# A change to a kernel

A Trainium2 kernel in Tile for eight cores. Each change is traced through the code before it is run; then its result is given, and at the end why.

## The inputs

From the reference program:

~~~python
kernel_name = 'mk_vit_tower_d1_tok_img1024_r4_2f1231'
~~~

The reference program's inputs, by name, type and shape, before any split over the cores:

~~~text
x: bfloat16 [16, 3, 96, 96]
L0_tok_W: bfloat16 [256, 768]
L0_tok_b: bfloat16 [256]
L0_tok_cls_token: bfloat16 [1, 1, 256]
L0_tok_pos_embedding: bfloat16 [1, 37, 256]
L0_attn_Wq: bfloat16 [256, 1024]
L0_attn_Wk: bfloat16 [256, 512]
L0_attn_Wv: bfloat16 [256, 512]
L0_attn_Wo: bfloat16 [1024, 256]
L0_ffn_shared_up: bfloat16 [2, 128, 256]
L0_ffn_shared_down: bfloat16 [2, 256, 128]
L0_ffn_routed_up: bfloat16 [16, 128, 256]
L0_ffn_routed_down: bfloat16 [16, 256, 128]
L0_ffn_router_w: bfloat16 [16, 256]
~~~

## The kernel

This version passes the check below.

~~~python
import numpy as np
import ml_dtypes
from concourse import mybir
BF = mybir.dt.bfloat16
F32 = mybir.dt.float32
AF = mybir.ActivationFunctionType
ALU = mybir.AluOpType
AX = mybir.AxisListType
ET = mybir.EngineType
NB, T, D = 2, 37, 128
NT = NB * T
NH, NKV = 8, 4
E = 256
R8 = ("core_a", "core_b", "hbm")
def input_shard_spec():
    return {
        "x": (R8, None, None, None),
        "L0_ffn_routed_up": (R8, None, None),
        "L0_ffn_routed_down": (R8, None, None),
    }
def _constants():
    c = np.zeros((128, 4 * NT + T), np.float32)
    inv = 1.0 / 10000.0 ** (np.arange(0, D, 2, dtype=np.float32) / D)
    pos = np.tile(np.arange(T, dtype=np.float32), NB)
    ang = np.outer(np.concatenate([inv, inv]), pos)
    quarter = float(D) ** -0.25
    c[:, 0:NT] = np.cos(ang) * quarter
    sign = np.where(np.arange(D) < D // 2, -1.0, 1.0)[:, None]
    c[:, NT:2 * NT] = np.sin(ang) * sign * quarter
    t = np.arange(NT)
    ok = (t[:, None] // T == t[None, :] // T) & (t[None, :] <= t[:, None])
    c[:NT, 2 * NT:3 * NT] = np.where(ok, 0.0, -1e30)
    s = t % T
    sel = np.zeros((128, NT), np.float32)
    sel[s, t] = 1.0
    sel[T, s == 0] = 1.0
    sel[T + 1, s > 0] = 1.0
    c[:, 3 * NT:4 * NT] = sel
    causal = np.where(np.arange(T)[None, :] <= np.arange(T)[:, None], 0.0, -1e30)
    c[0:T, 4 * NT:] = causal
    c[64:64 + T, 4 * NT:] = causal
    return c.astype(ml_dtypes.bfloat16)
def kernel(tc, ins, outs):
    nc = tc.nc
    consts = nc.inline_tensor(_constants(), name="vit_consts")
    x = ins["x"]
    out_rows = outs[0][:, :, :].rearrange("(r b) s f -> (b s) r f", r=8)
    with tc.sbuf_pool(name="w", bufs=1) as wp, tc.sbuf_pool(name="a", bufs=1) as ap, \
            tc.psum_pool(name="hp", bufs=2) as hpool, tc.psum_pool(name="sp", bufs=3) as spool, \
            tc.psum_pool(name="ps", bufs=3) as pp:
        nc.scalar.preload_act_table_set("natural_log_exp_and_others")
        Wz = ap.tile([128, 256], BF, name="Wz")
        nc.vector.memset(Wz[:], 0.0)
        R = wp.tile([128, E], BF, name="R")
        nc.vector.memset(R[:], 0.0)
        ident_t = ap.tile([128, 128], BF, name="ident")
        nc.vector.memset(ident_t[:], 1.0)
        nc.gpsimd.affine_select(ident_t[:], ident_t[:], pattern=[[-1, 128]], compare_op=ALU.is_equal, fill=0.0, base=0, channel_multiplier=1)
        nc.gpsimd.dma_start(out=R[T:T + 1, :], in_=ins["L0_tok_cls_token"][0, :, :])
        ident = ident_t[:]
        Xr = ap.tile([128, 2, 6, 8, 16], BF, name="Xr")
        nc.vector.memset(Xr[:], 0.0)
        XT = ap.tile([128, 2, 3, NT], BF, name="XT")
        nc.vector.memset(XT[:], 0.0)
        RW = wp.tile([128, E], BF, name="RW")
        nc.gpsimd.memset(RW[:], 0.0)
        ones = ap.tile([NT, 128], BF, name="ones")
        nc.vector.memset(ones[:], 1.0)
        CJ = ap.tile([128, 3, 128], BF, name="CJ")
        nc.vector.memset(CJ[:], -1.0 / E)
        epsb = ap.tile([NT, 1], F32, name="epsb")
        nc.vector.memset(epsb[:], 1e-5)
        X = wp.tile([36, 1536], BF, name="X")
        nc.sync.dma_start(out=X[:], in_=x[:, :, :, :].rearrange("b c (hp p) w -> (b c hp) (p w)", hp=6))
        W0 = wp.tile([128, 2, 256], BF, name="W0")
        W12 = wp.tile([128, 2, 512], BF, name="W12")
        W = [W0[:], W12[:, :, 0:256], W12[:, :, 256:512]]
        Wd = ins["L0_tok_W"][:, :].rearrange("(a p) d -> p a d", p=128)
        nc.scalar.dma_start(out=W0[:], in_=Wd[:, :, 0:256])
        nc.sync.dma_start(out=W12[:], in_=Wd[:, :, 256:768])
        C = wp.tile([128, 4 * NT + T], BF, name="C")
        nc.scalar.dma_start(out=C[:], in_=consts[:, :])
        nc.sync.dma_start(out=R[0:T, :], in_=ins["L0_tok_pos_embedding"][0, :, :])
        Wk = wp.tile([128, 2, 512], BF, name="Wk")
        nc.sync.dma_start(out=Wk[:], in_=ins["L0_attn_Wk"][:, :].rearrange("(a p) d -> p a d", p=128))
        nc.sync.dma_start(out=R[T + 1:T + 2, :], in_=ins["L0_tok_b"][:].rearrange("(o e) -> o e", o=1))
        oU = wp.tile([128, 2, 256], BF, name="oU")
        nc.sync.dma_start(out=oU[:], in_=ins["L0_ffn_routed_up"][:, :, :].rearrange("r e h -> e r h"))
        Wq = [wp.tile([128, 2, 512], BF, name=f"Wq{i}") for i in range(2)]
        Wqd = ins["L0_attn_Wq"][:, :].rearrange("(a p) d -> p a d", p=128)
        nc.sync.dma_start(out=Wq[0][:], in_=Wqd[:, :, 0:512])
        nc.sync.dma_start(out=Wq[1][:], in_=Wqd[:, :, 512:1024])
        oD = wp.tile([128, 2, 256], BF, name="oD")
        for r in range(2):
            nc.sync.dma_start(out=oD[:, r:r + 1], in_=ins["L0_ffn_routed_down"][r:r + 1, :, :].rearrange("r (p two) e -> p r (two e)", two=2))
        Wv = wp.tile([128, 2, 512], BF, name="Wv")
        for a in range(2):
            nc.sync.dma_start(out=Wv[:, a], in_=ins["L0_attn_Wv"][128 * a:128 * a + 128, :])
        Wo = wp.tile([128, 8, 256], BF, name="Wo")
        Wod = ins["L0_attn_Wo"][:, :].rearrange("(a p) d -> p a d", p=128)
        for a, b in ((0, 4), (4, 8)):
            nc.sync.dma_start(out=Wo[:, a:b], in_=Wod[:, a:b])
        nc.sync.dma_start(out=RW[0:16, :], in_=ins["L0_ffn_router_w"][:, :])
        sU = wp.tile([128, 2, 256], BF, name="sU")
        for r in range(2):
            nc.sync.dma_start(out=sU[:, r:r + 1], in_=ins["L0_ffn_shared_up"][r:r + 1, :, :].rearrange("r e h -> e r h"))
        sD = wp.tile([128, 2, 256], BF, name="sD")
        sDd = ins["L0_ffn_shared_down"][:, :, :].rearrange("r (p two) e -> p r (two e)", two=2)
        for r, lo, hi in ((0, 0, 128), (1, 0, 64), (1, 64, 128)):
            nc.sync.dma_start(out=sD[lo:hi, r:r + 1], in_=sDd[lo:hi, r:r + 1])
        mask1 = C[0:NT, 2 * NT:3 * NT]
        NP = 64 + T
        mask = C[0:NP, 4 * NT:].unsqueeze(1).to_broadcast([NP, 4, T])
        identp = ident_t[0:NP].rearrange("p (i c) -> p i c", i=2)[:, :, 0:T]
        sel = C[:, 3 * NT:4 * NT]
        UT = ap.tile([128, 8, 2, 2, 128], BF, name="UT")
        DT = ap.tile([128, 8, 2, 2, 128], BF, name="DT")
        every = ap.tile([NT, 8, E], BF, name="every")
        cc_scope = tc.collective(replica_groups=[list(range(8))], shared_outs=[UT[:], DT[:], every[:]], sems=4)
        cc = cc_scope.__enter__()
        semU, semD, semG, semG2 = cc.sems
        sched = tc.manual_schedule(engines={ET.PE, ET.DVE, ET.Activation})
        sched.__enter__()
        hT = [hpool.tile([128, NT], F32, name=f"hT{c}", tag="h") for c in range(2)]
        def warm(n, tile):
            flat = tile[:].rearrange("p a b -> p (a b)")[:, 0:256]
            for _ in range(n):
                nc.tensor.matmul(flat, lhsT=Wz[:, 0:128], rhs=Wz[:], start=True, stop=True, skip_group_check=True)
        warm(10, spool.tile([128, 2, 128], F32, name="pz0", tag="s"))
        Xv = X[:].rearrange("q (hf p w c) -> q hf p w c", hf=2, p=8, w=6)
        for hf in range(2):
            nc.vector.tensor_copy(Xr[0:36, hf].rearrange("q w p c -> q p w c"), Xv[:, hf])
        WT = ap.tile([128, 6, 256], BF, name="WT")
        def w_transpose(pw, c, hf):
            for eh in range(2):
                nc.tensor.transpose(pw[:, eh * 128:(eh + 1) * 128], W[c][:, eh, hf * 128:(hf + 1) * 128], ident)
        pX = [pp.tile([128, 3, 2, 6, 6], BF, name="pX", tag="ps") for _ in range(2)]
        def x_transposes(hf):
            for w in range(6):
                nc.tensor.transpose(pX[hf][:, :, :, w, :].rearrange("p c b h -> p b c h"), Xr[:, hf, w].rearrange("q p c -> q (p c)"), ident[:, 0:36])
        def x_evac(hf):
            nc.vector.tensor_copy(
                XT[:, hf].rearrange("p c (b t) -> p (c b) t", b=2)[:, :, 1:T].rearrange("p g (h w) -> p g h w", w=6),
                pX[hf][:].rearrange("p c b w h -> p (c b) h w"))
        def embed(k, first=False, last=False, cs=(0, 1)):
            for c in cs:
                nc.tensor.matmul(hT[c][:], lhsT=WT[:, k, c * 128:(c + 1) * 128], rhs=XT[:, k % 2, k // 2, :], start=first, stop=last, skip_group_check=True)
        x_transposes(0)
        pw0 = pp.tile([128, 2, 256], BF, name="pw0", tag="ps")
        pw1 = spool.tile([128, 2, 256], BF, name="pw1", tag="s")
        pw2 = [spool.tile([128, 256], BF, name="pw2", tag="s") for _ in range(2)]
        for hf in range(2):
            w_transpose(pw0[:, hf], 0, hf)
        x_evac(0)
        nc.scalar.copy(WT[:, 0:2, :], pw0[:])
        x_transposes(1)
        x_evac(1)
        for hf in range(2):
            w_transpose(pw1[:, hf], 1, hf)
        nc.vector.tensor_copy(WT[:, 2:4, :], pw1[:])
        for hf in range(2):
            w_transpose(pw2[hf], 2, hf)
        nc.scalar.copy(WT[:, 4, :], pw2[0][:])
        nc.vector.tensor_copy(WT[:, 5, :], pw2[1][:])
        embed(0, first=True)
        embed(1)
        embed(2)
        embed(3)
        for c in range(2):
            nc.tensor.matmul(hT[c][:], lhsT=R[:, c * 128:(c + 1) * 128], rhs=sel, start=False, stop=False, skip_group_check=True)
        for c in range(2):
            embed(4, cs=(c,))
            embed(5, last=True, cs=(c,))
        nc.vector.tensor_scalar_add(CJ[:, 1, :], ident, -1.0 / E)
        def row(dst, src):
            nc.tensor.transpose(dst, src.to_broadcast([NT, 128]), ident[0:NT, 0:NT])
        def centred(pt, h, m):
            for c in range(2):
                nc.tensor.matmul(pt[:, c, :], lhsT=h[:, c * 128:(c + 1) * 128], rhs=ident[0:NT, 0:NT], start=c == 0, stop=False, skip_group_check=True)
            nc.tensor.matmul(pt[:], lhsT=m.to_broadcast([NT, 128]), rhs=nident[:].unsqueeze(1).to_broadcast([NT, 2, NT]), start=False, stop=True, skip_group_check=True)
        def t_expert(src, pw=None, rs=(0, 1)):
            if pw is None:
                pw = spool.tile([128, 2, 2, 128], BF, name="pwx", tag="s")
            for r in rs:
                for c in range(2):
                    nc.tensor.transpose(pw[:, r, c, :], src[:, r, c * 128:(c + 1) * 128], ident)
            return pw
        def rot(i, src, engs, t=None):
            if t is None:
                t = ap.tile([128, 2, 4, 2, 64], BF, name=f"rot{i}")
            v = src[:].rearrange("p a (h two d) -> p (a h) two d", two=2, d=64)
            tv = t[:].rearrange("p a h two d -> p (a h) two d")
            for s in range(2):
                if engs[s]:
                    engs[s].tensor_copy(tv[:, :, s, :], v[:, :, 1 - s, :])
            return t
        def mask_rows(S):
            nc.tensor.matmul(S, lhsT=ident[0:NP, 0:NP], rhs=mask, start=True, stop=False, skip_group_check=True)
        def mask_columns(ST, heads):
            nc.tensor.matmul(ST, lhsT=mask1, rhs=ident[0:NT, 0:NT].unsqueeze(1).to_broadcast([NT, heads, NT]), start=True, stop=False, skip_group_check=True)
        UTm = ap.tile([128, 2, 2, 128], BF, name="UTm")
        DTm = ap.tile([128, 2, 2, 128], BF, name="DTm")
        rk = rot(0, Wk, [nc.gpsimd] * 2)
        pwU = t_expert(oU)
        S0 = spool.tile([128, 4, T], F32, name="S0", tag="s")
        ST0 = spool.tile([128, 4, NT], F32, name="ST0", tag="s")
        S1 = spool.tile([128, 4, T], F32, name="S1", tag="s")
        mask_rows(S0[0:NP])
        mask_columns(ST0[0:NT], 4)
        hb = ap.tile([128, 2, NT], BF, name="hb")
        nc.vector.tensor_copy(hb[:, 0, :], hT[0][:])
        nc.scalar.copy(hb[:, 1, :], hT[1][:])
        nc.vector.tensor_copy(UTm[:], pwU[:])
        pt1 = [pp.tile([128, NT], F32, name="pt1", tag="ps") for _ in range(2)]
        for k in range(2):
            for c in range(2):
                nc.tensor.matmul(pt1[c][:], lhsT=CJ[:, 1 if k == c else 0, :], rhs=hb[:, k, :], start=k == 0, stop=k == 1)
        pHc = pp.tile([NT, 2, 128], F32, name="pHc", tag="ps")
        for k in range(2):
            nc.tensor.matmul(pHc[:], lhsT=hb[:, k, :], rhs=CJ[:, 1 - k:3 - k, :], start=k == 0, stop=k == 1)
        xT = ap.tile([128, 2, NT], BF, name="xT1")
        nc.vector.tensor_copy(xT[:, 0, :], pt1[0][:])
        nc.scalar.copy(xT[:, 1, :], pt1[1][:])
        mask_rows(S1[0:NP])
        prs = hpool.tile([128, NT], BF, name="prs", tag="h")
        ST1 = [hpool.tile([128, 2, NT], F32, name="ST1a", tag="h"), None]
        mask_columns(ST1[0][0:NT], 2)
        rq = [rot(1, Wq[0], [nc.vector, nc.gpsimd]), None]
        sq = ap.tile([NT, E], BF, name="sq")
        ss = ap.tile([NT, 1], F32, name="ss")
        nc.scalar.activation(sq[:], pHc[:].rearrange("t a p -> t (a p)"), AF.Square, accum_out=ss[:])
        lv1 = ap.tile([NT, 1], F32, name="lv1")
        nc.scalar.activation(lv1[:], ss[:], AF.Ln, bias=epsb[:], scale=1.0 / E)
        rs1 = ap.tile([NT, 1], F32, name="rs1")
        rb1 = ap.tile([NT, 1], BF, name="rb1")
        nc.scalar.activation(rb1[:], lv1[:], AF.Exp, scale=-0.5)
        csr = ap.tile([128, 2, NT], BF, name="csr")
        cs = csr[:].unsqueeze(2).to_broadcast([128, 2, 3, NT])
        def rope_tables():
            seenA = ap.tile([128, 1], BF, name="seenA")
            nc.vector.tensor_copy(seenA[:], rawA[:, 1, 0, 0:1])
            row(prs[:], rb1[:])
            nc.vector.tensor_tensor(csr[:], C[:, 0:2 * NT].rearrange("p (k t) -> p k t", k=2), prs[:].unsqueeze(1).to_broadcast([128, 2, NT]), op=ALU.mult)
        cc.remote_dma_broadcast_einops(UT[:].rearrange("p R a b c -> p R (a b c)"), UTm[:].rearrange("p a b c -> p (a b c)"), remote_sem=semU, repeat="R p f -> S p R f")
        ORDER = [(0, 1, 4), (5, 6, 7), (2, 3, 8), (9, 10, 11)]
        def head_w(hh):
            if hh < 4:
                return Wk[:].rearrange("p a (h d) -> p a h d", h=4)[:, :, hh], rk[:, :, hh].rearrange("p a two d -> p a (two d)")
            q, j = divmod(hh - 4, 4)
            return Wq[q][:].rearrange("p a (h d) -> p a h d", h=4)[:, :, j], rq[q][:, :, j].rearrange("p a two d -> p a (two d)")
        def qk(g, between=None):
            ps = pp.tile([128, 2, 3, NT], F32, name="pqk", tag="ps")
            for j, hh in enumerate(ORDER[g]):
                for r, wt in enumerate(head_w(hh)):
                    if between and (j, r) == (0, 1):
                        between()
                    for c in range(2):
                        nc.tensor.matmul(ps[:, r, j, :], lhsT=wt[:, c, :], rhs=xT[:, c, :], start=c == 0, stop=c == 1)
            return ps
        def rope(g, ps, lo=0, hi=3, ab=None):
            if ab is None:
                ab = ap.tile([128, 2, 3, NT], BF, name=f"ab{g}")
            nc.vector.tensor_tensor(ab[:, :, lo:hi, :], ps[:, :, lo:hi, :], cs[:, :, lo:hi, :], op=ALU.mult)
            return ab
        def drain(g, ps):
            raw = ap.tile([128, 2, 3, NT], BF, name=f"raw{g}")
            nc.scalar.copy(raw[:], ps[:])
            return raw
        def kadd(g, ab, eng):
            K = ap.tile([128, 2, NT], BF, name=f"K{g}")
            eng.tensor_tensor(K[:], ab[:, 0, 0:2], ab[:, 1, 0:2], op=ALU.add)
            return K
        def scores(S, abk, abq, K):
            for j in range(4):
                a = abk[:, :, 2] if j == 0 else abq[:, :, j - 1]
                for i in range(2):
                    for r in range(2):
                        nc.tensor.matmul(S[64 * i:64 * i + T, j, :], lhsT=a[:, r, i * T:i * T + T], rhs=K[:, j // 2, i * T:i * T + T], start=False, stop=r == 1, skip_group_check=True)
        def scores_t(ST, abk, abq, K):
            for j in range(4):
                a = abk[:, :, 2] if j == 0 else abq[:, :, j - 1]
                for r in range(2):
                    nc.tensor.matmul(ST[j // 2][0:NT, j % 2, :], lhsT=K[:, j // 2, :], rhs=a[:, r], start=False, stop=False, skip_group_check=True)
        def softmax_max(g, S):
            nmx = ap.tile([NP, 4], BF, name=f"nmx{g}")
            nc.vector.tensor_reduce(nmx[:], S[0:NP], axis=AX.X, op=ALU.max, negate=True)
            return nmx
        def subtract_max(ST, nmx):
            for j in range(4):
                nc.tensor.matmul(ST[j // 2][0:NT, j % 2, :].rearrange("p (i c) -> p i c", i=2), lhsT=nmx[:, j:j + 1].to_broadcast([NP, NT]), rhs=identp, start=False, stop=True, skip_group_check=True)
        def softmax_exp(g, ST):
            PT = ap.tile([NT, 4, NT], BF, name=f"PT{g}")
            for k in range(2):
                nc.scalar.activation(PT[:, 2 * k:2 * k + 2], ST[k][0:NT], AF.Exp)
            return PT
        def attend(g, PT, pO, j):
            for h in (2 * j, 2 * j + 1):
                nc.tensor.matmul(pS[g][:, h:h + 1], lhsT=PT[:, h, :], rhs=ones[:, 0:1], start=True, stop=True, skip_group_check=True)
            yield
            kv = g * 2 + j
            nc.tensor.matmul(pO[:, 2 * j:2 * j + 2, :], lhsT=V[:, kv * 128:(kv + 1) * 128], rhs=PT[:, 2 * j:2 * j + 2, :], start=True, stop=True)
            yield
        def inverse(g):
            ri = ap.tile([NT, 4], BF, name=f"ri{g}")
            with nc.allow_low_precision("softmax weights are rounded to bf16"):
                nc.vector.reciprocal(ri[:], pS[g][:])
            return ri
        OT = ap.tile([128, NH, NT], BF, name="OT")
        def attended(g, pO, parts):
            O = ap.tile([128, 4, NT], BF, name=f"O{g}")
            for lo, hi in parts:
                nc.scalar.copy(O[:, lo:hi], pO[:, lo:hi])
            return O
        def spread(g, ri):
            pR = [pp.tile([128, 2, NT], BF, name="pRa", tag="ps"), spool.tile([128, 2, NT], BF, name="pRb", tag="s")]
            for j in range(4):
                nc.tensor.transpose(pR[j // 2][:, j % 2, :], ri[:, j:j + 1].to_broadcast([NT, 128]), ident[0:NT, 0:NT])
            return pR
        def normalize(g, O, pR):
            for k in range(2):
                nc.vector.tensor_tensor(OT[:, 4 * g + 2 * k:4 * g + 2 * k + 2, :], pR[k][:], O[:, 2 * k:2 * k + 2], op=ALU.mult)
        def project(h0, h1):
            for c in range(2):
                for h in range(h0, h1):
                    nc.tensor.matmul(H[c][:], lhsT=OT[:, h, :], rhs=Wo[:, h, c * 128:(c + 1) * 128], start=False, stop=h == NH - 1, skip_group_check=True)
        pv = None
        def v_half(c):
            nc.tensor.matmul(pv[:], lhsT=xT[:, c, :], rhs=Wv[:, c, :], start=c == 0, stop=c == 1)
        pA = [pp.tile([128, 3, NT], F32, name="pqk", tag="ps") for _ in range(2)]
        rawA = ap.tile([128, 2, 3, NT], BF, name="raw0")
        for r in range(2):
            for j, hh in enumerate(ORDER[0]):
                for c in range(2):
                    nc.tensor.matmul(pA[r][:, j, :], lhsT=head_w(hh)[r][:, c, :], rhs=xT[:, c, :], start=c == 0, stop=c == 1)
        nc.vector.tensor_copy(rawA[:, 0], pA[0][:])
        nc.scalar.copy(rawA[:, 1], pA[1][:])
        rq[1] = rot(2, Wq[1], [nc.vector, nc.gpsimd])
        pB = qk(1)
        rawB = drain(1, pB)
        pC = qk(2, rope_tables)
        abA = rope(0, rawA, 0, 2)
        KA = kadd(0, abA, nc.gpsimd)
        rope(0, rawA, 2, 3, abA)
        abB = rope(1, rawB)
        rawC = drain(2, pC)
        abC = rope(2, rawC, 0, 2)
        KC = kadd(1, abC, nc.gpsimd)
        rope(2, rawC, 2, 3, abC)
        pD = qk(3)
        rawD = drain(3, pD)
        abD = rope(3, rawD)
        nc.scalar.activation(rs1[:], lv1[:], AF.Exp, scale=-0.5)
        pv = pp.tile([NT, 512], F32, name="pv", tag="ps")
        v_half(0)
        v_half(1)
        ST1[1] = pp.tile([128, 2, NT], F32, name="ST1b", tag="ps")
        mask_columns(ST1[1][0:NT], 2)
        V = ap.tile([NT, 512], BF, name="V")
        nc.scalar.mul(V[:], pv[:], rs1[:])
        scores(S0, abA, abB, KA)
        nm0 = softmax_max(0, S0)
        ST0 = [ST0[:, 0:2], ST0[:, 2:4]]
        scores_t(ST0, abA, abB, KA)
        scores(S1, abC, abD, KC)
        nm1 = softmax_max(1, S1)
        subtract_max(ST0, nm0)
        PT0 = softmax_exp(0, ST0)
        scores_t(ST1, abC, abD, KC)
        subtract_max(ST1, nm1)
        H = [hpool.tile([NT, 128], F32, name=f"H{c}", tag="h") for c in range(2)]
        def residual(c):
            nc.tensor.matmul(H[c][:], lhsT=hb[:, c, :], rhs=ident, start=True, stop=False, skip_group_check=True)
        residual(0)
        PT1 = softmax_exp(1, ST1)
        pS = [spool.tile([NT, 4], F32, name="pS", tag="s") for _ in range(2)]
        nident = ap.tile([NT, NT], BF, name="nident")
        nc.vector.tensor_scalar_mul(nident[:], ident[0:NT, 0:NT], -1.0)
        pO0 = pp.tile([128, 4, NT], F32, name="pO", tag="ps")
        for j in range(2):
            list(attend(0, PT0, pO0, j))
        ri0 = inverse(0)
        O0 = attended(0, pO0, ((0, 2), (2, 4)))
        pwD = t_expert(oD, None, (0,))
        pO1 = pp.tile([128, 4, NT], F32, name="pO", tag="ps")
        list(attend(1, PT1, pO1, 0))
        last = attend(1, PT1, pO1, 1)
        next(last)
        pR0 = spread(0, ri0)
        seen0 = ap.tile([128, 1], BF, name="seen0")
        nc.vector.tensor_copy(seen0[:], O0[:, 0, 0:1])
        ri1 = inverse(1)
        normalize(0, O0, pR0)
        next(last)
        O1 = attended(1, pO1, ((0, 2), (2, 4)))
        t_expert(oD, pwD, (1,))
        residual(1)
        pR1 = spread(1, ri1)
        seenR = ap.tile([128, 1], BF, name="seenR")
        nc.vector.tensor_copy(seenR[:], pR1[0][:, 0, 0:1])
        normalize(1, O1, pR1)
        nc.scalar.copy(DTm[:], pwD[:])
        cc.remote_dma_broadcast_einops(DT[:].rearrange("p R a b c -> p R (a b c)"), DTm[:].rearrange("p a b c -> p (a b c)"), remote_sem=semD, repeat="R p f -> S p R f")
        project(0, 2)
        project(2, 4)
        project(4, 8)
        sUT = ap.tile([128, 2, 2, 128], BF, name="sUT")
        sDT = ap.tile([128, 2, 2, 128], BF, name="sDT")
        RT = ap.tile([128, 2, 16], BF, name="RT")
        pr = spool.tile([128, 2, 16], BF, name="pr", tag="s")
        for c in range(2):
            nc.tensor.transpose(pr[:, c, :], RW[:, c * 128:(c + 1) * 128], ident[:, 0:16])
        nc.scalar.mul(RT[:], pr[:], 0.5)
        st2 = ap.tile([NT, 2, 6], F32, name="st2")
        hb2 = ap.tile([NT, E], BF, name="hb2")
        for c in range(2):
            nc.vector.bn_stats(st2[:, c], H[c][:])
            nc.scalar.copy(hb2[:, c * 128:(c + 1) * 128], H[c][:])
        mv2 = ap.tile([NT, 2], BF, name="mv2")
        nc.vector.bn_aggr(mv2[:], st2[:])
        lv2 = ap.tile([NT, 1], F32, name="lv2")
        nc.scalar.activation(lv2[:], mv2[:, 1:2], AF.Ln, bias=epsb[:])
        rb2 = ap.tile([NT, 1], BF, name="rb2")
        nc.scalar.activation(rb2[:], lv2[:], AF.Exp, scale=-0.5)
        nc.scalar.preload_act_table(AF.Gelu)
        pwS = t_expert(sU)
        pwS2 = t_expert(sD)
        nc.vector.tensor_copy(sUT[:], pwS[:])
        pt2 = pp.tile([128, 2, NT], F32, name="pt2", tag="ps")
        centred(pt2, hb2, mv2[:, 0:1])
        xc2 = ap.tile([128, 2, NT], BF, name="xc2")
        nc.vector.tensor_copy(xc2[:], pt2[:])
        prs2 = spool.tile([128, NT], BF, name="prs2", tag="s")
        row(prs2[:], rb2[:])
        x2 = ap.tile([128, 2, NT], BF, name="x2")
        nc.vector.tensor_tensor(x2[:], xc2[:], prs2[:].unsqueeze(1).to_broadcast([128, 2, NT]), op=ALU.mult)
        nc.vector.tensor_copy(sDT[:], pwS2[:])
        cc.wait_inc(semU, 16, acquire=[UT[:]])
        cc.wait_inc(semD, 16, acquire=[DT[:]])
        pl = spool.tile([NT, 16], F32, name="pl", tag="s")
        for c in range(2):
            nc.tensor.matmul(pl[:], lhsT=x2[:, c, :], rhs=RT[:, c, :], start=c == 0, stop=c == 1)
        SLOTS = [(16, 17, 0, 1, 2, 3), (4, 5, 6, 7, 8, 9), (10, 11, 12, 13, 14, 15)]
        def up_w(e):
            return sUT[:, e - 16] if e >= 16 else UT[:, e // 2, e % 2]
        def down_w(e):
            return sDT[:, e - 16] if e >= 16 else DT[:, e // 2, e % 2]
        pu = []
        def up(g):
            p = pp.tile([128, 6, NT], F32, name="pu", tag="ps")
            for j, e in enumerate(SLOTS[g]):
                for c in range(2):
                    nc.tensor.matmul(p[:, j, :], lhsT=up_w(e)[:, c, :], rhs=x2[:, c, :], start=c == 0, stop=c == 1)
            pu.append(p)
        m8 = ap.tile([NT, 8], F32, name="m8")
        nc.vector.max(m8[:], pl[:])
        th = ap.tile([NT, 16], F32, name="th")
        nc.scalar.activation(th[:], pl[:], AF.Tanh, bias=m8[:, 0:1], scale=-1.0)
        up(0)
        up(1)
        up(2)
        act = [ap.tile([128, 6, NT], BF, name=f"act{g}") for g in range(3)]
        for g in range(3):
            nc.scalar.activation(act[g][:], pu[g][:], AF.Gelu)
        om = ap.tile([NT, 16], F32, name="om")
        nc.vector.tensor_scalar_add(om[:], th[:], 1.0)
        top = ap.tile([NT, 16], F32, name="top")
        nc.vector.tensor_scalar(top[:], pl[:], m8[:, 3:4], None, op0=ALU.is_ge)
        rb = ap.tile([NT, 16], F32, name="rb")
        nc.vector.reciprocal(rb[:], om[:])
        g1 = ap.tile([NT, 17], BF, name="g1")
        nc.vector.scalar_tensor_tensor(g1[:, 0:16], rb[:], -0.5, top[:], op0=ALU.add, op1=ALU.mult)
        half = ap.tile([NT, 16], F32, name="half")
        se = ap.tile([NT, 1], F32, name="se")
        nc.vector.tensor_scalar(half[:], rb[:], -0.5, 0.0, op0=ALU.add, op1=ALU.add, accum_out=se[:])
        seen = ap.tile([128, 1], BF, name="seen")
        nc.vector.tensor_copy(seen[:], act[0][:, 0, 0:1])
        rse = ap.tile([NT, 1], F32, name="rse")
        nc.vector.reciprocal(rse[:], se[:])
        pY = [pp.tile([128, NT], F32, name="pY0", tag="ps"), None]
        PG = [(0, 2), (2, 8), (8, 13), (13, 17)]
        pg = [(pp if b == 2 else spool).tile([128, hi - lo, NT], BF, name=f"pg{b}", tag="ps" if b == 2 else "s") for b, (lo, hi) in enumerate(PG)]
        def gate(k):
            src = g1[:, k:k + 1] if k < 13 else g2[:, k - 13:k - 12]
            b = [lo <= k < hi for lo, hi in PG].index(True)
            nc.tensor.transpose(pg[b][:, k - PG[b][0]], src.to_broadcast([NT, 128]), ident[0:NT, 0:NT])
        pY[1] = pp.tile([128, NT], F32, name="pY1", tag="ps")
        Hp = [H[b][:].rearrange("t (p two) -> t two p", two=2) for b in range(2)]
        ag = [ap.tile([128, 6, NT], BF, name=f"ag{g}") for g in range(3)]
        def gate_mul(b, k0, k1):
            g, j = divmod(k0 + 2, 6)
            lo = k0 - PG[b][0]
            nc.vector.tensor_tensor(ag[g][:, j:j + k1 - k0], pg[b][:, lo:lo + k1 - k0], act[g][:, j:j + k1 - k0], op=ALU.mult)
        def expert(g, j):
            return (act if SLOTS[g][j] >= 16 else ag)[g][:, j, :]
        def down_t(g, lo, hi, cs=(0, 1)):
            for j in range(lo, hi):
                e = SLOTS[g][j]
                for c in cs:
                    nc.tensor.matmul(pY[c][:], lhsT=down_w(e)[:, c, :], rhs=expert(g, j), start=e == 0, stop=e == 12, skip_group_check=True)
        def down(g, lo, hi):
            for j in range(lo, hi):
                for b in range(2):
                    nc.tensor.matmul(Hp[b], lhsT=expert(g, j), rhs=down_w(SLOTS[g][j])[:, :, 64 * b:64 * b + 64], start=False, stop=False, skip_group_check=True)
        down(0, 0, 1)
        for k in range(8):
            gate(k)
        gate_mul(0, 0, 2)
        down(0, 1, 2)
        for k in range(8, 13):
            gate(k)
        g2 = ap.tile([NT, 4], BF, name="g2")
        nc.scalar.copy(g2[:, 3:4], rse[:])
        nc.vector.tensor_scalar_mul(g2[:, 0:3], g1[:, 13:16], rse[:])
        down_t(0, 2, 4)
        for k in range(13, 17):
            gate(k)
        rows = ap.tile([128, NT], BF, name="rows")
        nc.scalar.copy(rows[:], pg[3][:, 3])
        gate_mul(1, 2, 4)
        gate_mul(1, 4, 8)
        gate_mul(2, 8, 10)
        gate_mul(2, 10, 13)
        gate_mul(3, 13, 16)
        seen1 = ap.tile([128, 1], BF, name="seen1")
        nc.vector.tensor_copy(seen1[:], rows[:, 0:1])
        down_t(0, 4, 6)
        down_t(1, 0, 2)
        YT = ap.tile([128, 2, NT], BF, name="YT")
        for c in range(2):
            down_t(1, 2, 6, (c,))
            down_t(2, 0, 3, (c,))
            nc.vector.tensor_tensor(YT[:, c, :], pY[c][:], rows[:], op=ALU.mult)
        down(2, 3, 6)
        for c in range(2):
            for b in range(2):
                nc.tensor.matmul(Hp[b][:, c, :], lhsT=YT[:, c, :], rhs=ident[:, 64 * b:64 * b + 64], start=False, stop=c == 1, skip_group_check=True)
        mine = ap.tile([NT, E], BF, name="mine")
        nc.vector.tensor_copy(mine[:, 0:128], H[0][:])
        nc.scalar.copy(mine[:, 128:256], H[1][:])
        sched.__exit__(None, None, None)
        PARTS = ((slice(0, T), semG), (slice(T, NT), semG2))
        for rows, sem in PARTS:
            cc.remote_dma_broadcast_einops(every[rows], mine[rows], remote_sem=sem, repeat="R p f -> S p R f")
        for rows, sem in PARTS:
            cc.wait_inc(sem, 16, acquire=[every[rows]])
        cc_scope.__exit__(None, None, None)
        for rows, sem in PARTS:
            nc.sync.dma_start(out=out_rows[rows], in_=every[rows])
~~~

## The check

Each version is built for the chip and then run in the instruction-level simulator with its race detector on. The run must end, and the outputs must be finite and agree with the reference within bounds. A version can fail by a data race, a semaphore race, a deadlock, NaN or inf, wrong values, a read of memory that it has not written, or a refusal by the build. The simulator fills memory that was never written with NaN and refuses most reads of bytes that still belong to an earlier tile. Tile gives a tile its slot at its first write; tiles of one tag take their slots in the order in which the code first writes them, while other ready work may be reordered; a deadlock over slots is found when the kernel is built.

## Change 1, to the kernel above

~~~diff
--- before.py
+++ after.py
@@ -417,10 +417,8 @@
             nc.scalar.copy(hb2[:, c * 128:(c + 1) * 128], H[c][:])
         mv2 = ap.tile([NT, 2], BF, name="mv2")
         nc.vector.bn_aggr(mv2[:], st2[:])
-        lv2 = ap.tile([NT, 1], F32, name="lv2")
-        nc.scalar.activation(lv2[:], mv2[:, 1:2], AF.Ln, bias=epsb[:])
         rb2 = ap.tile([NT, 1], BF, name="rb2")
-        nc.scalar.activation(rb2[:], lv2[:], AF.Exp, scale=-0.5)
+        nc.gpsimd.tensor_scalar(rb2[:], mv2[:, 1:2], 1e-5, -0.5, op0=ALU.add, op1=ALU.pow)
         nc.scalar.preload_act_table(AF.Gelu)
         pwS = t_expert(sU)
         pwS2 = t_expert(sD)
~~~

### Trace

1. The diff has one hunk. It removes the tile `lv2` ([74,1] F32, pool `a`) and two ScalarE ACTIVATEs: Ln of `mv2[:, 1:2]` with bias `epsb[:]`, and Exp with scale -0.5 into `rb2`. It adds one GpSimd `tensor_scalar` reading `mv2[:, 1:2]` with immediates 1e-5 and -0.5, ops add then pow, writing `rb2[:]` ([74,1] BF). No PSUM tile, psum tag, named semaphore or loop index changes.

2. Arithmetic. The old path gives exp(-0.5·ln(var + 1e-5)), since `epsb` is memset to 1e-5. The new path gives (var + 1e-5)^(-0.5), the same function. Op order: op0 add uses the first scalar, op1 pow the second. `half` uses the same form, `-0.5, 0.0, op0=ALU.add, op1=ALU.add`. Column 1 of `mv2` is the variance, as the old Ln read it, and column 0 the mean, passed to `centred` as `mv2[:, 0:1]`. Both versions read the variance after rounding to bf16, so that error is common to both. With var ≥ 0 the base is at least 1e-5, giving at most about 316: no NaN or inf from the power.

3. Is the operand legal for GpSimd? `mv2` and `rb2` come from `ap`, opened by `tc.sbuf_pool`, so no PSUM operand is involved. The Trainium skill's PSUM page forbids GpSimd any PSUM access; the PSUM source, `H[c]`, is still read by VectorE `bn_stats` and ScalarE copies. `mv2[:, 1:2]` starts 2 bytes into its row, a multiple of the bf16 size, which the SBUF page allows. Both sides have 74 partitions starting at 0 and one element.

4. Is pow accepted on this engine, and does a bf16 output trip the low-precision check? The Trainium skill does not say which ALU ops GpSimd takes, so this is a remaining uncertainty. On the output, `nc.vector.scalar_tensor_tensor(g1[:, 0:16], ...)` and `tensor_scalar_mul(g2[:, 0:3], ...)` write bf16 without the guard; the guarded line is `nc.vector.reciprocal(ri[:], ...)`. The new instruction has no accumulator output. No printed line shows a refusal.

5. Ordering. The writer of `mv2` is `nc.vector.bn_aggr(mv2[:], st2[:])`, two lines above. The new reader is on another engine, and the access is an ordinary tile read, so Tile records a RAW dependency and emits a semaphore wait. The reader of `rb2` is `row(prs2[:], rb2[:])`, a PE transpose, which gets a wait on Pool in place of one on ScalarE. Neither tile is written again, so no WAR arises.

6. Does Pool fall foul of `tc.manual_schedule(engines={ET.PE, ET.DVE, ET.Activation})`? Pool is outside that set, but `kadd(0, abA, nc.gpsimd)` and `rot(0, Wk, [nc.gpsimd] * 2)` are already Pool work inside the scope with PE consumers. Dependencies therefore cross the scope's boundary in both directions.

7. Could Pool block in a cycle? The new op needs `bn_aggr`, which needs `H[0]` and `H[1]` from `project(4, 8)`. The expert sends read `UTm` and `DTm`, written before that projection, and all printed before the new op. The `cc.wait_inc(semU, 16, ...)` and semD waits need peers' sends, none of which reads `rb2`. The engine those waits occupy is not printed; even on Pool ahead of the new op, they are met by sends that precede it. PE reaches `row(prs2...)` after `centred`, which needs DVE results but not `rb2`. No cycle forms.

8. Which waits leave with the ACTIVATEs? They ordered ScalarE after `bn_aggr`. The next ScalarE line is `nc.scalar.preload_act_table(AF.Gelu)`, and it now follows the `hb2` copies directly. No Ln or Exp remains after it; the last Exp, `softmax_exp(1, ST1)`, comes earlier. Later Tanh and Gelu run as they did.

9. Pool neighbours. The cross-core GpSimd hazard of the Trainium skill's GPSIMD page needs a Pool reader of another Pool core's output. Here the input comes from VectorE and the output goes to PE, so no Pool-to-Pool dependency exists. Removing `lv2` only frees SBUF, and `lv2` has no other reader.

10. Weighing. The riskiest new access is the Pool read of `mv2` written by DVE, closed by Tile's tracked dependency on `bn_aggr(mv2[:], ...)`. What remains open is builder support for pow on GpSimd. The forecast is a pass with the same values to within rounding.

Verdict before the run: it passes the check (chance of passing: 82 in 100).

### Result

The version was refused by the build.

~~~text
AssertionError: tensor_scalar on nc.gpsimd: op0=add and op1=pow must each be one of bypass, add, subtract, mult, max, min, is_equal, is_gt, is_ge, is_le, is_lt, the Pool engine's TENSOR_SCALAR op set (neuron-cc: NCC_IXCG966 "Instruction engine check failed (Pool)"; a bit-vector op pair is a Vector-engine-only form there, NCC_IBIR766). not_equal and the bit-vector ops run on nc.vector.tensor_scalar; divide, pow, mod and abs_max on neither engine's tensor_scalar
~~~

## Why change 1 failed

Another version passed the same check. Against the failing version:

~~~diff
--- before.py
+++ after.py
@@ -373,6 +373,8 @@
         residual(0)
         PT1 = softmax_exp(1, ST1)
         pS = [spool.tile([NT, 4], F32, name="pS", tag="s") for _ in range(2)]
+        mhalf = ap.tile([NT, 1], F32, name="mhalf")
+        nc.gpsimd.memset(mhalf[:], -0.5)
         nident = ap.tile([NT, NT], BF, name="nident")
         nc.vector.tensor_scalar_mul(nident[:], ident[0:NT, 0:NT], -1.0)
         pO0 = pp.tile([128, 4, NT], F32, name="pO", tag="ps")
@@ -417,8 +419,10 @@
             nc.scalar.copy(hb2[:, c * 128:(c + 1) * 128], H[c][:])
         mv2 = ap.tile([NT, 2], BF, name="mv2")
         nc.vector.bn_aggr(mv2[:], st2[:])
+        ve2 = ap.tile([NT, 1], F32, name="ve2")
+        nc.gpsimd.tensor_scalar_add(ve2[:], mv2[:, 1:2], 1e-5)
         rb2 = ap.tile([NT, 1], BF, name="rb2")
-        nc.gpsimd.tensor_scalar(rb2[:], mv2[:, 1:2], 1e-5, -0.5, op0=ALU.add, op1=ALU.pow)
+        nc.gpsimd.tensor_tensor(rb2[:], ve2[:], mhalf[:], op=ALU.pow)
         nc.scalar.preload_act_table(AF.Gelu)
         pwS = t_expert(sU)
         pwS2 = t_expert(sD)
~~~

The build refuses one instruction: `nc.gpsimd.tensor_scalar(rb2[:], mv2[:, 1:2], 1e-5, -0.5, op0=ALU.add, op1=ALU.pow)`. The rule comes from the message: on `nc.gpsimd`, each op of a `tensor_scalar` must be one of bypass, add, subtract, mult, max, min, is_equal, is_gt, is_ge, is_le, is_lt. Here op0, add, is in that set and op1, pow, is not. The assertion fires on the op pair alone. Shapes, dtypes, values and ordering play no part, and the formula (var + 1e-5)^(-0.5) is sound.

The message adds that pow belongs to neither engine's `tensor_scalar`, so naming `nc.vector` for the same form would not be accepted either (not run).

The repair splits the instruction. `nc.gpsimd.tensor_scalar_add(ve2[:], mv2[:, 1:2], 1e-5)` keeps only the add, which the set allows. `nc.gpsimd.tensor_tensor(rb2[:], ve2[:], mhalf[:], op=ALU.pow)` moves the power to a two-tensor form, whose exponent comes from `nc.gpsimd.memset(mhalf[:], -0.5)`. The passing run shows that the build accepts pow there. This cures the fault: the refused form is gone, the computed function is the same, and no check is bypassed.

On a chip. The build refuses this version, so no program exists and nothing reaches a chip.

The trace in hindsight. Step 4 went wrong. It asked whether pow is accepted on this engine, answered that the Trainium skill does not say which ALU ops GpSimd takes, and ended with "No printed line shows a refusal." An unanswered legality question was thus counted towards a pass, and step 10 called the open point "builder support for pow" while ranking the `mv2` read as the riskiest new access.

Step 2 compared the form with `half`, but that line is `nc.vector.tensor_scalar` with add and add and an `accum_out`, so it shows nothing about pow or Pool. The printed kernel uses `ALU.pow` nowhere. Its Pool compute is memset, `affine_select`, `tensor_copy` and a `tensor_tensor` add. The new line was therefore the first Pool `tensor_scalar` and the first pow at once, with no precedent in the kernel. Someone who knows Pool's TENSOR_SCALAR op set could have settled it from op1 alone. The ordering and arithmetic steps do not bear on the refusal. Step 7 did assume that the `cc.wait_inc` calls occupy some engine: as written here they execute nothing and hold no engine, and this core's later accesses to `UT` and `DT` wait for the counts. Its conclusion that no cycle forms is unaffected.

To carry over. When a change moves arithmetic to a `tensor_scalar` on `nc.gpsimd`, check op0 and op1 each against the op set that the message lists for that instruction on Pool. Acceptance of an op in `tensor_tensor`, as with pow here, does not carry over to `tensor_scalar`.
